# A change to a kernel

A Trainium2 kernel in raw Bass. Each change is traced through the code before it is run; then its result is given, and at the end why.

## The inputs

From the reference program:

~~~python
kernel_name = 'mk_gnn_preln_d1_gnn_r8_7dddfc'
_drawn_inputs = setup_inputs
def setup_inputs(seed: int=0):
    np.random.seed(seed)
    _w = jnp.asarray
    def _rec_inputs():
        import jax
        import jax.numpy as jnp
        _gk = jax.random.key(seed)
        x = -0.0003713 + 1 * jax.random.normal(jax.random.fold_in(_gk, 1), (6250, 256), jnp.float32)
        _s = jax.random.randint(jax.random.fold_in(_gk, 2), (50000,), 0, 6250, jnp.int32)
        _d = jax.random.randint(jax.random.fold_in(_gk, 3), (50000,), 0, 6250, jnp.int32)
        _loop = jnp.arange(6250, dtype=jnp.int32)
        src = jnp.concatenate([_s, _d, _loop])
        dst = jnp.concatenate([_d, _s, _loop])
        _o = jnp.argsort(dst, stable=True)
        src = src[_o]
        dst = dst[_o]
        return (x, src, dst)
    x, src, dst = _rec_inputs()
    def _L0_gnn_setup():
        import jax, jax.numpy as jnp
        import numpy as np
        N, E, D, K, L = (6250, 200000, 256, 4, 2)
        TAU = 1.0
        def _scatter_mean(src, row, num_segments):
            sums = jax.ops.segment_sum(src, row, num_segments=num_segments)
            cnt = jax.ops.segment_sum(jnp.ones((src.shape[0],), dtype=src.dtype), row, num_segments=num_segments)
            return sums / jnp.maximum(cnt, 1.0)[:, None]
        key = jax.random.key(seed)
        k1, k2, k3, k4, k5 = jax.random.split(key, 5)
        x = jax.random.normal(k1, (N, D), dtype=jnp.float32)
        edge_index = jax.random.randint(k2, (2, E), 0, N, dtype=jnp.int64)
        lim_w = float(np.sqrt(6.0 / (2 * D + D)))
        W = jax.random.uniform(k3, (L, K, 2 * D, D), minval=-lim_w, maxval=lim_w, dtype=jnp.float32)
        lim_e = float(np.sqrt(1.0 / D))
        envW = jax.random.uniform(k4, (L, D, K), minval=-lim_e, maxval=lim_e, dtype=jnp.float32)
        envb = jax.random.uniform(k5, (L, K), minval=-lim_e, maxval=lim_e, dtype=jnp.float32)
        return {'x': x, 'edge_index': edge_index, 'W': W, 'envW': envW, 'envb': envb}
    _L0_gnn_all = _L0_gnn_setup()
    _L0_gnn_in = {k: v for k, v in _L0_gnn_all.items() if k in ('W', 'envW', 'envb')}
    del _L0_gnn_all
    return {'x': x, 'src': src, 'dst': dst, 'L0_gnn_W': _L0_gnn_in['W'], 'L0_gnn_envW': _L0_gnn_in['envW'], 'L0_gnn_envb': _L0_gnn_in['envb']}
def setup_inputs(seed=0):
    import zlib
    import numpy as np
    out = dict(_drawn_inputs(seed))
    spreads = {}
    factors = {'L0_gnn_envb': 4.672}
    for name, (base, spread) in spreads.items():
        noise = np.random.default_rng([zlib.crc32(name.encode()), seed]).standard_normal(out[name].shape)
        drawn = base * np.exp(spread * noise) if base else spread * noise
        out[name] = jnp.asarray(drawn.astype(out[name].dtype))
    for name, factor in factors.items():
        out[name] = (out[name] * factor).astype(out[name].dtype)
    return out
~~~

## The kernel

This version passes the check below. Parts that the changes do not touch are left out, as marked.

~~~python
from contextlib import ExitStack
import concourse.bass as bass
from concourse import mybir
P = 128
ALU = mybir.AluOpType
ACT = mybir.ActivationFunctionType
AX = mybir.AxisListType
F32 = mybir.dt.float32
BF16 = mybir.dt.bfloat16
F16 = mybir.dt.float16
I32 = mybir.dt.int32
LN_EPS = 1e-5
NO_NODE = 1 << 20
UT = 4
RU = 8
LOAD = 7
PER_ROUND = 5
WIN = 8
GROUP = 4
LO_BITS = 14
TILE_BITS = 10
def gnn_kernel(nc, x, src, dst, W, envW, envb, out):
    N, D = x.shape
    E = src.shape[0]
    L, K, D2, _ = W.shape
    DC = D // P
    CC = D2 // P
    NB = -(-N // P)
    TAIL = N - (NB - 1) * P
    R = (NB - 1) // (PER_ROUND + 1)
    SPARSE = R * PER_ROUND + 1
    DENSE = R
    R_ALL = (NB - 1) // PER_ROUND
    LAST_ALL = NB - R_ALL * PER_ROUND
    assert SPARSE + DENSE == NB and L == 2 and TAIL < P and PER_ROUND % 2 == 1
    U = -(-E // (P * UT * RU)) * RU
    TURNS_ALL = U // RU
    TILES = U * UT
    PAIRS = TILES // 2
    STREAM = (NB - 1) * (U - 1) + U
    CH = next(c for c in range(1, 99) if PAIRS % c == 0 and PAIRS // c <= P)
    PR = PAIRS // CH
    assert PR % 2 == 0 and UT == 4 and RU == 8 and TILES < (1 << TILE_BITS) and STREAM < (1 << LO_BITS)
# ... lines 44 to 46 left out
    assert PAIRS <= HALF
    WINS = DENSE * (P // WIN)
# ... lines 49 to 51 left out
    SLOTS = RU * UT
    GW = GROUP * WIN
    assert 3 * TILES * 2 <= NB * P
    assert (XG - 2) * LOAD <= min((R - 1) * PER_ROUND, NB - DENSE)
# ... lines 56 to 62 stand in the diff
    ctx = ExitStack()
    def sb(name, shape, dt=F32):
        return ctx.enter_context(nc.sbuf_tensor(name, shape, dt))
    def psum(name, shape):
# ... lines 67 to 69 left out
    def take(eng, s, n=1):
        eng.wait_ge(s, n)
        eng.sem_inc(s, -n)
    with ctx:
# ... lines 74 to 78 left out
        ring = sb("ring", [P, RU, UT, ROW], BF16)
# ... lines 80 to 88 left out
        win_base = sb("win_base", [P, WINS])
        block_base = sb("block_base", [P, NB])
        src_t = sb("src_t", [P, TILES], I32)
        dst_t = sb("dst_t", [P, TILES])
        key_t = sb("key_t", [P, TILES + 2])
        lo_t = sb("lo_t", [P, TILES + 2])
        gather_idx = sb("gather_idx", [P, SLOTS], I32)
        plan = sb("plan", [1, PN], I32)
# ... lines 97 to 107 left out
        mix = sb("mix", [P, D])
# ... lines 109 to 144 left out
        s_gath = [[[sem(f"unit_gathered{l}_{k}_{h}") for h in range(2)] for k in range(RU)] for l in range(L)]
        s_idx = [[sem(f"idx_staged{l}_{h}") for h in range(2)] for l in range(L)]
# ... lines 147 to 151 left out
        s_bready = [sem(f"build_places{j}_ready") for j in range(GROUP)]
        s_bfree = [sem(f"build_places{j}_free") for j in range(GROUP)]
        s_win = [sem(f"window{p}_summed") for p in range(2)]
        s_wfree = [sem(f"window{p}_free") for p in range(2)]
# ... lines 156 to 172 left out
        s_mixfree = sem("products_taken")
# ... lines 174 to 179 left out
        s_zused = sem("dense_sums_taken")
# ... lines 181 to 186 left out
        def gather_first(pool, a, b):
            for s in range(a, b):
                pool.indirect_dma_start(
                    out=ring[:, s // UT, s % UT, 0:3 * D], out_offset=None, in_=zp_dram[0],
                    in_offset=bass.IndirectOffsetOnAxis(ap=src_t[:, s:s + 1], axis=0),
# ... lines 192 to 197 left out
        with edge_ctx:
# ... lines 199 to 214 left out
            NT = NB + WINS + 1
            block_end = ed("block_end", [P, NB])
            win_edge = ed("win_edge", [P, WINS + 1])
            cf = mean[0:1, 0:NT + 2]
            flag = ed("flag", [1, 2])
            all_lo = ed("all_lo", [1, NB])
            lohi = ed("lohi", [1, 2, NB])
# ... lines 222 to 227 stand in the diff
            round_no = ed("round_no", [1, R_ALL + 2])
            compared = w_sb[:].rearrange("p c k o -> p (c k o)")[0:PR, 0:CH * 2 * (WINS + 1)].rearrange(
                "p (c h w) -> p c h w", c=CH, h=2)
            left = ring[:, RU // 2:, :, :].rearrange("p u t r -> p (u t r)").bitcast(F32)[:, 0:2 * 8 * D].rearrange(
                "p (b t d) -> p b t d", b=2, d=D)
            def load_edges(eng, tile_i, array, first, signal):
                n = E - first
                full, rest = divmod(n, 2 * P)
                whole = min(full // PR, CH)
                eng.dma_start(tile_i[:, 0:whole, :], array[first:first + whole * PR * 2 * P].rearrange(
                    "(c p e) -> p c e", p=PR, e=2 * P)).then_inc(signal, 16)
                left = full - whole * PR
                if left:
                    a = first + whole * PR * 2 * P
                    eng.dma_start(tile_i[0:left, whole, :], array[a:a + left * 2 * P].rearrange(
                        "(p e) -> p e", e=2 * P)).then_inc(signal, 16)
                if rest:
                    a = first + full * 2 * P
                    eng.dma_start(tile_i[left:left + 1, whole, 0:rest], array[a:a + rest].rearrange(
                        "(o e) -> o e", o=1)).then_inc(signal, 16)
            def edge_dmas(first):
                full, rest = divmod(E - first, 2 * P)
# ... lines 250 to 254 left out
            with nc.Block() as block:
                @block.sync
                def _(sp):
# ... lines 258 to 290 left out
                def _(pool):
# ... lines 292 to 310 left out
                    count_up(win_edge[:], WIN, WINS + 1, SPARSE * P).then_inc(s_const, 1)
                    count_up(win_base[:], KEYS, WINS, SPARSE * P // WIN * KEYS).then_inc(s_const, 1)
                    count_up(odd_i[:], 0, 1, 0, 1).then_inc(s_const, 1)
                    count_up(all_lo[:], U - 1, NB, 0).then_inc(s_const, 1)
                    count_up(round_no[:], 1, R_ALL + 2, 0).then_inc(s_const, 1)
                    nc.gpsimd.memset(ring[:, 0:RU // 2, :, 3 * D:], 1.0).then_inc(s_const, 1)
                    nc.gpsimd.memset(zp[:, :, 3 * D:], 1.0).then_inc(s_const, 1)
                    nc.gpsimd.memset(key_t[:, TILES:], -1.0).then_inc(s_const, 1)
                    nc.gpsimd.memset(lo_t[:, TILES:], -1.0).then_inc(s_const, 1)
# ... lines 320 to 334 left out
                def _(dve):
                    def settle(ins):
                        ins.then_inc(s_vec, 1)
                        take(dve, s_vec)
# ... lines 339 to 361 left out
                    def compare_firsts():
# ... lines 363 to 367 left out
                        nc.vector.tensor_scalar(even_col[:], odd_i[:], -1.0, 1.0, ALU.mult,
                                                ALU.add).then_inc(s_cmp, 1)
# ... lines 370 to 378 left out
                    def move_turned(i):
                        table, h = (src_t, dst_t)[i // 2], i % 2
                        dve.wait_ge(s_turned, i + 1)
                        nc.vector.tensor_copy(table[:, 0:TILES].rearrange("p (v h) -> p v h", h=2)[:, :, h],
                                              mix_ps[h][:, 0:PAIRS]).then_inc(s_moved, 1)
                    def sum_falls():
# ... lines 385 to 387 left out
                        settle(nc.vector.reduce_sum(falls[:, 0:1], fall, AX.XY))
                        dve.wait_ge(s_far, edge_dmas(2 * P))
                        settle(nc.vector.tensor_tensor(fall, dst_i, far_i, ALU.is_equal))
                        nc.vector.reduce_sum(falls[:, 1:2], fall, AX.XY).then_inc(s_cmp, 1)
                    def make_plan():
                        dve.wait_ge(s_count, 1)
                        settle(nc.vector.tensor_copy(cf, lg_ps[0:1, 0:NT + 2]))
                        hi, wc = cf[:, 0:NB], cf[:, NB:NB + WINS + 1]
                        settle(nc.vector.tensor_tensor(flag[:, 0:1], cf[:, NT:NT + 1], cf[:, NT + 1:NT + 2], ALU.add))
                        settle(nc.vector.tensor_scalar(flag[:, 0:1], flag[:, 0:1], 1.0, None, ALU.min))
                        settle(nc.vector.tensor_scalar(flag[:, 1:2], flag[:, 0:1], -1.0, 1.0, ALU.mult, ALU.add))
                        every, some = flag[:, 0:1], flag[:, 1:2]
                        settle(nc.vector.memset(lohi[:], 0.0))
                        settle(nc.vector.tensor_scalar(lohi[:, 1, :], hi, 1.0, None, ALU.max))
                        settle(nc.vector.tensor_scalar(lohi[:, 0, 1:NB], lohi[:, 1, 0:NB - 1], -1.0, None, ALU.add))
                        nc.vector.tensor_scalar(lohi2[:, 0, :], all_lo[:], every, None, ALU.mult)
                        settle(nc.vector.tensor_scalar(lohi2[:, 1, :], all_lo[:], float(U), every, ALU.add, ALU.mult))
                        settle(nc.vector.scalar_tensor_tensor(out=lohi[:], in0=lohi[:], scalar=some, in1=lohi2[:],
                                                              op0=ALU.mult, op1=ALU.add))
                        settle(nc.vector.tensor_copy(ints[:, :, 0:NB], lohi[:]))
                        settle(nc.vector.tensor_scalar(ints[:, 1, 0:NB], ints[:, 1, 0:NB], LO_BITS, None,
                                                       ALU.logical_shift_left))
                        settle(nc.vector.tensor_tensor(plan[:, BP:BP + NB], ints[:, 0, 0:NB], ints[:, 1, 0:NB],
                                                       ALU.bitwise_or))
                        settle(nc.vector.tensor_scalar(win_f[:, 1, :], wc[:, 1:WINS + 1], 1.0, None, ALU.max))
# ... lines 413 to 418 stand in the diff
                        settle(nc.vector.tensor_tensor(plan[:, WP:WP + WINS], ints[:, 0, :], ints[:, 1, :],
                                                       ALU.bitwise_or))
                        settle(nc.vector.tensor_scalar(plan[:, DM:DM + R_ALL + 2], round_no[:], float(DENSE - 1), None,
                                                       ALU.min))
                        settle(nc.vector.tensor_scalar(turns_f[:, 0:1], every, float(R_ALL - R), float(R), ALU.mult,
                                                       ALU.add))
                        settle(nc.vector.tensor_copy(plan[:, RR:RR + 1], turns_f[:, 0:1]))
                        settle(nc.vector.tensor_scalar(turns_f[:, 0:1], every, float(LAST_ALL - 1), 1.0, ALU.mult,
                                                       ALU.add))
                        settle(nc.vector.tensor_copy(plan[:, LL:LL + 1], turns_f[:, 0:1]))
                        settle(nc.vector.tensor_scalar(turns_f[:, 1:2], lohi[:, 1, SPARSE - 1:SPARSE], some, None,
                                                       ALU.mult))
                        settle(nc.vector.scalar_tensor_tensor(out=turns_f[:, 2:3], in0=lohi[:, 1, NB - 1:NB],
                                                              scalar=every, in1=turns_f[:, 1:2], op0=ALU.mult,
                                                              op1=ALU.add))
                        settle(nc.vector.tensor_scalar(turns_f[:, 3:4], turns_f[:, 2:3], float(RU - 1),
                                                       float(2 * RU), ALU.add, ALU.max))
                        settle(nc.vector.tensor_copy(turns_i[:, 0:1], turns_f[:, 3:4]))
                        settle(nc.vector.tensor_scalar(plan[:, TT:TT + 1], turns_i[:, 0:1], 3, None,
# ... lines 438 to 457 left out
                def _(act):
# ... lines 459 to 476 left out
                def _(pe):
# ... lines 478 to 505 left out
        with main_ctx:
            onehot = mb("onehot", [P, 2, 7, UT, P], BF16)
            counts_sb = mb("counts_sb", [P, NB, P], BF16)
            build_lo = mb("build_lo", [P, GROUP, 2, P], BF16)
            build_key = mb("build_key", [P, GROUP, 2, KEYS], BF16)
            def rounds_of(eng):
                return eng.value_load(plan[0:1, RR:RR + 1], min_val=R, max_val=R_ALL)
            def lasts_of(eng):
                return eng.value_load(plan[0:1, LL:LL + 1], min_val=1, max_val=LAST_ALL)
            def sparse_block(eng, r, i):
                return nc.s_assert_within(eng.snap(r * PER_ROUND + i), 0, NB - 1,
                                          skip_runtime_bounds_check_because="rounds * blocks_per_round < NB")
            ORDER = PER_ROUND + 1
            def block_of(eng, r, dn, k):
                if k < PER_ROUND:
                    return sparse_block(eng, r, k)
                if k == PER_ROUND:
                    return eng.snap(dn + SPARSE)
                return sparse_block(eng, r, k - 1)
            def dense_no(eng, r):
                return eng.value_load(plan[0:1, bass.ds(r + DM, 1)], min_val=0, max_val=DENSE - 1)
            def units_of(eng, blk):
                packed = eng.value_load(plan[0:1, bass.ds(blk + BP, 1)], min_val=1 << LO_BITS,
                                        max_val=(STREAM << LO_BITS) + STREAM)
                lo = nc.s_assert_within(eng.snap(packed % (1 << LO_BITS)), 0, STREAM - 1,
                                        skip_runtime_bounds_check_because="packed so")
                hi = nc.s_assert_within(eng.snap(packed >> LO_BITS), 1, STREAM,
                                        skip_runtime_bounds_check_because="packed so")
                return lo, hi
            def unit_no(u):
# ... lines 536 to 541 stand in the diff
                        use(i)
                        if i == 1:
                            between()
                with eng.Else():
                    use(0)
                    for i in range(1, STRAIGHT - 1):
# ... lines 548 to 557 stand in the diff
                    "(t p) d -> p t d", p=P)).then_inc(s_zload[g], 16)
            with nc.Block() as block:
                @block.gpsimd
                def _(pool):
                    turns = pool.value_load(plan[0:1, TT:TT + 1], min_val=2, max_val=-(-STREAM // RU))
                    nc.gpsimd.memset(ring[:, RU // 2:, :, 3 * D:], 1.0).then_inc(s_ones, 1)
                    for l in range(L):
# ... lines 565 to 568 left out
                        with pool.Fori(0 if l else 1, turns) as turn:
                            for k in range(RU):
                                if k % (RU // 2) == 0:
                                    take(pool, s_idx[l][k // (RU // 2)], 16)
                                take(pool, s_free[l])
                                for t in range(UT):
                                    s = k * UT + t
                                    pool.indirect_dma_start(
                                        out=ring[:, k, t, 0:3 * D], out_offset=None, in_=zp_dram[l],
                                        in_offset=bass.IndirectOffsetOnAxis(ap=gather_idx[:, s:s + 1], axis=0),
                                    ).then_inc(s_gath[l][k][t // 2], 16)
                @block.sync
                def _(sp):
                    turns = sp.value_load(plan[0:1, TT:TT + 1], min_val=2, max_val=-(-STREAM // RU))
                    half = SLOTS // 2
                    for l in range(L):
                        if l:
                            with sp.Fori(0, rounds_of(sp)) as _:
                                take(sp, s_zkept)
                                take(sp, s_zused)
# ... lines 589 to 595 left out
                        with sp.Fori(0, turns) as turn:
                            after = sp.snap((turn + 1) % TURNS_ALL)
                            for k in range(RU):
                                for h in range(2):
                                    sp.wait_ge(s_gath[l][k][h], turn * 32 + 32)
                                sp.sem_inc(s_landed[l], 1)
                                if k % (RU // 2) == RU // 2 - 1:
                                    h = k // (RU // 2)
                                    sp.dma_start(gather_idx[:, h * half:(h + 1) * half],
                                                 src_t[:, bass.ds(after * SLOTS + h * half, half)]).then_inc(
# ... lines 606 to 609 left out
                def _(dve):
                    rounds = rounds_of(dve)
                    def settle(ins):
                        ins.then_inc(s_vec, 1)
                        take(dve, s_vec)
                    for h in range(2):
                        dve.sem_inc(s_ohf[h], 1)
                    for j in range(GROUP):
                        dve.sem_inc(s_bfree[j], 1)
                    dve.sem_inc(s_mixfree, 1)
                    others_from = [dve.alloc_register(f"others_from{h}") for h in range(2)]
                    others_to = [dve.alloc_register(f"others_to{h}") for h in range(2)]
                    def compare(h, u, place):
                        first = dve.snap((u % U) * UT)
                        return nc.vector.tensor_tensor(
                            onehot[:, h, place, :, :], nodes[:, h, :].unsqueeze(1).to_broadcast([P, UT, P]),
                            dst_t[:, bass.ds(first, UT)].unsqueeze(2).to_broadcast([P, UT, P]),
                            ALU.is_equal)
                    def compare_rest(h):
                        start, end = dve.snap(others_from[h]), dve.snap(others_to[h])
                        with dve.If(start < end):
# ... lines 631 to 641 stand in the diff
                        head_units(dve, n, use, lambda: None)
                        more_units(dve, n, use)
                        compare(h, lo, 0).then_inc(s_ohset, 1)
                        dve.reg_mov(others_from[h], lo + PLACES)
                        dve.reg_mov(others_to[h], hi)
                    def window_tiles(dn, g, j):
                        w = dve.snap(dn * (NG * GROUP) + (g * GROUP + j))
                        packed = dve.value_load(plan[0:1, bass.ds(w + WP, 1)], min_val=1 << TILE_BITS,
                                                max_val=(TILES << TILE_BITS) + TILES)
                        lo = nc.s_assert_within(dve.snap(packed % (1 << TILE_BITS)), 0, TILES - 1,
                                                skip_runtime_bounds_check_because="packed so")
                        hi = nc.s_assert_within(dve.snap(packed >> TILE_BITS), 1, TILES,
                                                skip_runtime_bounds_check_because="packed so")
                        return w, lo, hi
                    def tile_keys(w, j, t):
                        take(dve, s_bfree[j])
                        for v in range(2):
                            nc.vector.tensor_scalar(build_lo[:, j, v, :], lo16[:], lo_t[:, bass.ds(t + v, 1)],
                                                    None, ALU.is_equal)
                            ins = nc.vector.tensor_scalar(build_key[:, j, v, :], key16[:],
# ... lines 662 to 672 stand in the diff
                                                                   skip_runtime_bounds_check_because="below hi"))
                    def make_keys():
                        room = counts_sb[:].rearrange("p c n -> p (c n)").bitcast(I32)
                        t_n, t_a, t_b = [room[:, i * TILES:(i + 1) * TILES] for i in range(3)]
# ... lines 677 to 679 left out
                        settle(nc.vector.scalar_tensor_tensor(out=key_t[:, 0:TILES], in0=t_a, scalar=float(KEYS),
                                                              in1=t_b, op0=ALU.mult, op1=ALU.add))
                        nc.vector.tensor_scalar(t_a, src_t[:], P - 1, None, ALU.bitwise_and)
                        settle(nc.vector.tensor_scalar(t_n, src_t[:], 7, None, ALU.logical_shift_right))
                        nc.vector.scalar_tensor_tensor(out=key_t[:, 0:TILES], in0=t_n, scalar=float(WIN),
                                                       in1=key_t[:, 0:TILES], op0=ALU.mult, op1=ALU.add)
                        settle(nc.vector.tensor_copy(lo_t[:, 0:TILES], t_a))
                    def keep_z(blk, par):
                        whole = zp[:, bass.ds(blk, 1), :]
                        settle(nc.vector.tensor_tensor(rest[:], whole[:, :, 0:D], whole[:, :, D:2 * D], ALU.add))
                        nc.vector.tensor_tensor(z_in[:, par, :], rest[:], whole[:, :, 2 * D:3 * D],
                                                ALU.add).then_inc(s_zin, 1)
# ... lines 692 to 697 left out
                    def take_logits(l):
                        take(dve, s_logit)
                        settle(nc.vector.tensor_tensor(logits[:], lg_ps[:, 0:K], bias[:, l * K:(l + 1) * K], ALU.add))
                        nc.vector.tensor_reduce(negmax[:], logits[:], AX.X, ALU.max, negate=True).then_inc(s_nmax, 1)
# ... lines 702 to 705 left out
                    def combine(l):
                        take(dve, s_zs)
                        for k in range(K):
# ... lines 709 to 711 left out
                            ins = nc.vector.scalar_tensor_tensor(
                                out=mix[:], in0=mix_ps[i][:, j:j + D], scalar=wts[:, k:k + 1], in1=mix[:],
                                op0=ALU.mult, op1=ALU.add)
# ... lines 715 to 718 left out
                        if l == L - 1:
                            take(dve, s_over)
                            dve.sem_inc(s_mixfree, 1)
                            take(dve, s_xin, 16)
                            take(dve, s_ofree)
                            nc.vector.scalar_tensor_tensor(out=z_out[:], in0=mix[:], scalar=0.0, in1=x_in[:],
# ... lines 725 to 731 stand in the diff
                        nc.vector.tensor_tensor(parts[:, 2 * D:3 * D], rest[:], parts[:, D:2 * D],
                                                ALU.subtract).then_inc(s_lo, 1)
                    lasts = lasts_of(dve)
                    for l in range(L):
# ... lines 736 to 775 stand in the diff
                        def last():
                            take_logits(l)
                            take_weights()
                            combine(l)
                            if first:
                                split()
                        last()
                        with dve.If(lasts > 1):
# ... lines 784 to 790 stand in the diff
                                take_mean(0)
                                last()
                @block.scalar
                def _(act):
                    rounds = rounds_of(act)
                    act.sem_inc(s_zfs, 16)
                    act.sem_inc(s_hls, 16)
                    act.sem_inc(s_out, 16)
                    act.sem_inc(s_ast, 16)
                    for p in range(2):
                        act.sem_inc(s_wfree[p], 1)
                    def move_windows(dn, g, which):
                        if g == 0 and which[0] == 0:
                            take(act, s_ast, 16)
                        for j in which:
# ... lines 806 to 811 left out
                            act.sem_inc(s_wfree[j % 2], 1)
                        if g == NG - 1 and which[-1] == GROUP - 1:
                            act.dma_start(a_dram[bass.ds(dn, 1), :, :].rearrange("o p e -> p (o e)"),
                                          counts_sb[:].rearrange("p c n -> p (c n)")).then_inc(s_ast, 16)
                    def load_counts(dn):
                        act.dma_start(counts_sb[:].rearrange("p c n -> p (c n)"),
                                      a_dram[bass.ds(dn, 1), :, :].rearrange("o p e -> p (o e)")).then_inc(s_ald, 16)
# ... lines 819 to 821 left out
                    def fetch(blk, par, what):
                        if what == "z":
                            to, table, signal = z_in[:, par, :], z1_dram, s_zfetch[par]
                            act.dma_start(to, table[bass.ds(blk * P, P), :]).then_inc(signal, 16)
                            return
                        with act.If(blk < NB - 1):
                            whole = nc.s_assert_within(blk, 0, NB - 2,
                                                       skip_runtime_bounds_check_because="just compared")
                            act.dma_start(x_in[:], x[bass.ds(whole * P, P), :]).then_inc(s_xin, 16)
                        with act.Else():
                            act.dma_start(x_in[0:TAIL, :], x[(NB - 1) * P:N, :]).then_inc(s_xin, 16)
                    def weigh(l, par, meanwhile=lambda: None):
# ... lines 834 to 838 left out
                        nc.scalar.activation(mix[:], z_in[:, par, :], ACT.Copy, scale=wts[:, K:K + 1]).then_inc(s_zs, 1)
                        if l == L - 1:
                            take(act, s_out, 16)
                            act.sem_inc(s_ofree, 1)
# ... lines 843 to 848 stand in the diff
                            nc.scalar.activation(parts[:, 0:D], mix[:], ACT.Relu).then_inc(s_hi, 1)
                    def finish(l, blk):
                        if l < L - 1:
                            take(act, s_lo)
                            act.dma_start(zp_dram[l + 1][bass.ds(blk * P, P), :],
                                          parts[:]).then_inc(s_hls, 16)
                            act.dma_start(z1_dram[bass.ds(blk * P, P), :], z_out[:]).then_inc(s_zfs, 16)
                        else:
                            take(act, s_res)
                            with act.If(blk < NB - 1):
                                whole = nc.s_assert_within(blk, 0, NB - 2,
                                                           skip_runtime_bounds_check_because="just compared")
                                act.dma_start(out[bass.ds(whole * P, P), :], z_out[:]).then_inc(s_out, 16)
# ... lines 862 to 865 left out
                    for l in range(L):
                        first = l == 0
                        if not first:
                            take(act, s_zfs, 16)
                            take(act, s_hls, 16)
                            act.sem_inc(s_z1[0], 1)
                            act.sem_inc(s_z1[1], 1)
                            fetch(act.snap(rounds * 0), 0, "z")
# ... lines 874 to 880 left out
                        with act.Fori(0, rounds) as r:
                            dn = dense_no(act, r)
                            dn1 = dense_no(act, r + 1)
                            for k in range(ORDER):
                                blk = block_of(act, r, dn, k)
                                if not first:
                                    fetch(block_of(act, r, dn, k + 1), (k + 1) % 2, "z")
# ... lines 888 to 893 left out
                                if first and k < NG:
                                    weigh(l, k % 2, lambda: move_windows(dn, k, (0,)))
                                    move_windows(dn, k, (1, 2, 3))
                                    if k == NG - 1:
                                        act.sem_inc(s_built, 1)
# ... lines 899 to 903 left out
                                if first and k == 0:
                                    act.sem_inc(s_zkept, 1)
# ... lines 906 to 914 left out
                        with act.If(lasts > 1):
                            with act.Fori(1, lasts) as i:
                                blk = nc.s_assert_within(act.snap(rounds * PER_ROUND + i), 0, NB - 1,
# ... lines 918 to 924 left out
                def _(pe):
# ... lines 926 to 937 left out
                    def header(blk, into):
                        def bounds():
                            into["lo"], into["hi"] = units_of(pe, blk)
                        def count():
                            into["n"] = pe.snap(into["hi"] - into["lo"])
                            into["at"] = [pe.snap(into["lo"] % RU)]
                        def places(a, b):
                            for i in range(a, b):
                                into["at"].append(pe.snap((into["lo"] + i) % RU))
                        return [bounds, count, lambda: places(1, 3), lambda: places(3, PLACES)]
                    def whole_header(blk):
                        into = {}
                        for step in header(blk, into):
                            step()
                        return into
                    def sparse_sum(l, head, h, bank, between):
                        def add(at, place):
                            if place:
                                take(pe, s_landed[l])
                            if place == PLACES:
                                take(pe, s_ohr)
                            for t in range(UT):
                                rows = ring[:, bass.ds(at, 1), t, :]
                                mm = pe.matmul(agg_ps[:, bank, 0:D + 1], onehot[:, h, place, t, :],
                                               rows[:, :, 2 * D:3 * D + 1], start=place == 0 and t == 0, stop=True,
                                               skip_group_check=True)
                                if t == 0 and place:
                                    mm.then_inc(s_free[l], 1)
                                for part in range(2):
                                    mm = pe.matmul(agg_ps[:, bank, 0:D], onehot[:, h, place, t, :],
                                                   rows[:, :, part * D:(part + 1) * D], start=False, stop=True,
                                                   skip_group_check=True)
                            if place == PLACES:
                                mm.then_inc(s_ohf[h], 1)
                        def add_unit(i):
# ... lines 973 to 982 stand in the diff
                                pe.wait_ge(s_zload[g], 16)
                            take(pe, s_ald, 16)
                        else:
# ... lines 986 to 993 left out
                                between()
                    def sums_over():
                        pe.transpose(lg_ps[:, P:2 * P], ident[:], ident[:]).then_inc(s_agg, 1)
# ... lines 997 to 1003 stand in the diff
                            take(pe, s_bready[j])
                            for v in range(2):
                                mm = pe.matmul(win_ps[p][:, 0:KEYS], build_lo[:, j, v, :], build_key[:, j, v, :],
# ... lines 1007 to 1015 stand in the diff
                        take(pe, s_mixfree)
                        for c in range(DC):
                            mm = pe.matmul(lg_ps[:, 0:K], turned[:, 0, c, :], envw_sb[:, l, c, :], start=(c == 0),
                                           stop=(c == DC - 1))
                            if c == 0 and more:
# ... lines 1021 to 1029 stand in the diff
                                w = w_sb[:, (1 - what) * DC + c, :, :].rearrange("p k o -> p (k o)")
                                mm = pe.matmul(mix_ps[i][:, :], turned[:, what, c, :], w[:, i * HALF:(i + 1) * HALF],
                                               start=n == 0, stop=n == 3)
                                if summed is not None:
                                    mm.then_inc(summed, 1)
                                    summed = None
                                if n == 3:
# ... lines 1037 to 1045 stand in the diff
                    lasts = lasts_of(pe)
                    pe.wait_ge(s_ones, 1)
                    for l in range(L):
                        first = l == 0
                        if not first:
                            pe.sem_inc(s_free[l], RU)
# ... lines 1052 to 1054 left out
                        with pe.Fori(0, rounds) as r:
                            dn = dense_no(pe, r)
                            head = whole_header(block_of(pe, r, dn, 1))
                            for k in range(ORDER):
                                bank = (k + 1) % 2
                                if k == PER_ROUND - 1:
                                    dense_sum(l, bank, lambda: turn(l, k % 2))
                                else:
                                    sparse_sum(l, head, (k + 1) % 2 if k < PER_ROUND else 0, bank,
                                               lambda: turn(l, k % 2))
                                into, steps = {}, ()
                                if k < ORDER - 1 and k + 2 != PER_ROUND:
                                    steps = header(block_of(pe, r, dn, k + 2), into)
                                tail(l, (dn, k) if first and k < NG else None, True, steps)
                                head = into
                        turn(l, 0)
                        tail(l, None, False)
                        with pe.If(lasts > 1):
                            with pe.Fori(1, lasts) as i:
                                blk = nc.s_assert_within(pe.snap(rounds * PER_ROUND + i), 0, NB - 1,
                                                         skip_runtime_bounds_check_because="the last blocks by edge")
                                sparse_sum(l, whole_header(blk), 0, 0, lambda: None)
# ... lines 1077 to 1080 left out
def kernel(**inputs):
# ... lines 1082 to 1086 left out
    for name in _INS:
        a = np.ascontiguousarray(inputs[name])
        arrays[f"in_{name}"] = a
        args.append(nc.dram_tensor(f"in_{name}", a.shape, mybir.dt.from_np(a.dtype), kind="ExternalInput").ap())
# ... lines 1091 to 1094 left out
~~~

## The check

Each version is built for the chip and then run in the instruction-level simulator with its race detector on. The run must end, and the outputs must be finite and agree with the reference within bounds. A version can fail by a data race, a semaphore race, a deadlock, NaN or inf, wrong values, a read of memory that it has not written, or a refusal by the build. The simulator fills memory that was never written with NaN and refuses most reads of bytes that still belong to an earlier tile. The race detector takes semaphore waits and drains, with what follows from them, as order. Queue order serves between TensorE's matmuls and transposes, except in the row-tile case below; on another engine it does not order a compute instruction's write after an earlier compute instruction's read, whatever the distance. It also counts as data races, when nothing orders them, two engines on one PSUM bank and 32-partition quadrant, reads included; two matmuls from different row tiles of one tiling mode into one bank and quadrant; and two Pool instructions in which different Q7 cores both read or both write the same 16 partitions, the cores being counted from each operand's start partition. A wait on an engine's compute instruction covers its earlier compute instructions. Most reads of SBUF or PSUM bytes last written under another tensor's name are refused, padding included.

## Change 1, to the kernel above

~~~diff
--- before.py
+++ after.py
@@ -56,7 +56,8 @@
     NG = P // GW
     assert NG < PER_ROUND
     BP, WP, WN, DM = 0, NB + 1, NB + 1 + WINS, NB + 1 + 2 * WINS
-    RR = DM + R_ALL + 2
+    WX = DM + R_ALL + 2
+    RR = WX + WINS // GROUP
     TT = RR + 1
     LL = TT + 1
     PN = LL + 1
@@ -222,6 +223,7 @@
             lohi2 = ed("lohi2", [1, 2, NB])
             win_f = z_in[0:1, :, 0:WINS]
             win_n = mix[0:1, 0:WINS]
+            most = mix[0:1, WINS:WINS + WINS // GROUP]
             ints = ed("ints", [1, 2, WINS], I32)
             turns_f = ed("turns_f", [1, 4])
             turns_i = ed("turns_i", [1, 2], I32)
@@ -413,6 +415,9 @@
                         settle(nc.vector.tensor_scalar(win_f[:, 0, :], wc[:, 0:WINS], -1.0, 0.0, ALU.add, ALU.max))
                         settle(nc.vector.tensor_tensor(win_n, win_f[:, 1, :], win_f[:, 0, :], ALU.subtract))
                         nc.vector.tensor_copy(plan[:, WN:WN + WINS], win_n)
+                        settle(nc.vector.tensor_reduce(most, win_n.rearrange("o (g j) -> o g j", j=GROUP), AX.X,
+                                                       ALU.max))
+                        nc.vector.tensor_copy(plan[:, WX:WX + WINS // GROUP], most)
                         settle(nc.vector.tensor_copy(ints[:], win_f))
                         settle(nc.vector.tensor_scalar(ints[:, 1, :], ints[:, 1, :], TILE_BITS, None,
                                                        ALU.logical_shift_left))
@@ -536,6 +541,7 @@
                 return nc.s_assert_within(u, 0, STREAM - 1,
                                           skip_runtime_bounds_check_because="lo <= unit < hi <= stream")
             STRAIGHT, PLACES = 4, 6
+            assert PLACES == STRAIGHT + 2
             def head_units(eng, n, use, between):
                 with eng.If(n >= STRAIGHT):
                     for i in range(STRAIGHT):
@@ -548,10 +554,12 @@
                         with eng.If(n > i):
                             use(i)
                     between()
-            def more_units(eng, n, use):
-                for i in range(STRAIGHT, PLACES):
-                    with eng.If(n > i):
-                        use(i)
+            def more_units(eng, n, use, others=lambda: None):
+                with eng.If(n > STRAIGHT):
+                    use(STRAIGHT)
+                    with eng.If(n > STRAIGHT + 1):
+                        use(STRAIGHT + 1)
+                        others()
             def reload_rows(eng, g):
                 a, b = xrange(g)
                 eng.dma_start(zp[:, a:b, 0:3 * D], zp_dram[1][a * P:b * P, :].rearrange(
@@ -631,11 +639,13 @@
                             with dve.Fori(start, end) as u:
                                 take(dve, s_ohf[h])
                                 compare(h, unit_no(u), PLACES).then_inc(s_ohr, 1)
-                    def compare_block(blk, h):
+                    def bounds(blk):
+                        lo, hi = units_of(dve, blk)
+                        return blk, lo, hi, dve.snap(hi - lo)
+                    def compare_block(head, h):
+                        blk, lo, hi, n = head
                         settle(nc.vector.tensor_scalar(nodes[:, h, :], node0[:], block_base[:, bass.ds(blk, 1)], None,
                                                        ALU.add))
-                        lo, hi = units_of(dve, blk)
-                        n = dve.snap(hi - lo)
                         def use(i):
                             if i:
                                 compare(h, unit_no(lo + i), i)
@@ -662,11 +672,8 @@
                                                           win_base[:, bass.ds(w, 1)],
                                                           key_t[:, bass.ds(t + v, 1)], ALU.add, ALU.is_equal)
                         ins.then_inc(s_bready[j], 1)
-                    def first_keys(dn, g, j):
-                        w, lo, hi = window_tiles(dn, g, j)
-                        tile_keys(w, j, lo)
-                    def other_keys(dn, g, j):
-                        w, lo, hi = window_tiles(dn, g, j)
+                    def other_keys(tiles, j):
+                        w, lo, hi = tiles
                         with dve.If(lo + 2 < hi):
                             with dve.Fori(lo + 2, hi, 2) as t:
                                 tile_keys(w, j, nc.s_assert_within(t, 0, TILES - 1,
@@ -725,7 +732,6 @@
                                                            op0=ALU.max, op1=ALU.add).then_inc(s_res, 1)
                     def split():
                         take(dve, s_hi)
-                        dve.sem_inc(s_mixfree, 1)
                         settle(nc.vector.scalar_tensor_tensor(out=rest[:], in0=mix[:], scalar=0.0,
                                                               in1=parts[:, 0:D], op0=ALU.max, op1=ALU.subtract))
                         settle(nc.vector.tensor_copy(parts[:, D:2 * D], rest[:]))
@@ -736,40 +742,43 @@
                         first = l == 0
                         if first:
                             keep_z(0, 0)
-                        compare_block(0, 0)
+                        compare_block(bounds(0), 0)
                         compare_rest(0)
-                        compare_block(1, 1)
+                        compare_block(bounds(1), 1)
                         if first:
                             make_keys()
                         take_mean(0)
                         with dve.Fori(0, rounds) as r:
                             dn = dense_no(dve, r)
                             for k in range(ORDER):
+                                build = first and k < NG
                                 if k != PER_ROUND - 1:
                                     compare_rest((k + 1) % 2 if k < PER_ROUND else 0)
+                                tiles = []
+                                if build:
+                                    for j in range(GROUP):
+                                        tiles.append(window_tiles(dn, k, j))
+                                        tile_keys(tiles[j][0], j, tiles[j][1])
+                                head = None
                                 if k < PER_ROUND - 2:
-                                    compare_block(sparse_block(dve, r, k + 2), k % 2)
+                                    head = bounds(sparse_block(dve, r, k + 2))
                                 elif k == PER_ROUND - 1:
-                                    compare_block(sparse_block(dve, r, PER_ROUND), 0)
+                                    head = bounds(sparse_block(dve, r, PER_ROUND))
+                                if first and k:
+                                    split()
+                                if head:
+                                    compare_block(head, k % 2 if k < PER_ROUND - 2 else 0)
                                 elif k == PER_ROUND:
                                     with dve.If(r + 1 < rounds):
-                                        compare_block(sparse_block(dve, r, PER_ROUND + 1), 1)
-                                build = first and k < NG
-                                if first and k:
-                                    split()
-                                if build:
-                                    for j in range(GROUP):
-                                        first_keys(dn, k, j)
+                                        compare_block(bounds(sparse_block(dve, r, PER_ROUND + 1)), 1)
                                 take_mean((k + 1) % 2)
-                                if first and k == PER_ROUND - 1:
-                                    dve.sem_inc(s_zused, 1)
                                 take_logits(l)
                                 if first:
                                     keep_z(block_of(dve, r, dn, k + 1), (k + 1) % 2)
                                 take_weights()
                                 if build:
                                     for j in range(GROUP):
-                                        other_keys(dn, k, j)
+                                        other_keys(tiles[j], j)
                                 combine(l)
                             if first:
                                 split()
@@ -784,7 +793,7 @@
                             with dve.Fori(1, lasts) as i:
                                 blk = nc.s_assert_within(dve.snap(rounds * PER_ROUND + i), 0, NB - 1,
                                                          skip_runtime_bounds_check_because="the last blocks by edge")
-                                compare_block(blk, 0)
+                                compare_block(bounds(blk), 0)
                                 if first:
                                     keep_z(blk, 0)
                                 compare_rest(0)
@@ -843,6 +852,7 @@
                     def begin(l):
                         if l < L - 1:
                             take(act, s_over)
+                            act.sem_inc(s_mixfree, 1)
                             take(act, s_zfs, 16)
                             take(act, s_hls, 16)
                             nc.scalar.activation(z_out[:], mix[:], ACT.Relu)
@@ -973,10 +983,11 @@
                             add(head["at"][i], i)
                         take(pe, s_ohset)
                         head_units(pe, head["n"], add_unit, between)
-                        more_units(pe, head["n"], add_unit)
-                        with pe.If(head["n"] > PLACES):
-                            with pe.Fori(head["lo"] + PLACES, head["hi"]) as u:
-                                add(pe.snap(unit_no(u) % RU), PLACES)
+                        def others():
+                            with pe.If(head["n"] > PLACES):
+                                with pe.Fori(head["lo"] + PLACES, head["hi"]) as u:
+                                    add(pe.snap(unit_no(u) % RU), PLACES)
+                        more_units(pe, head["n"], add_unit, others)
                     def dense_sum(l, bank, between):
                         if l:
                             for g in range(XG):
@@ -997,7 +1008,10 @@
                     def window_tiles(dn, g, j):
                         w = pe.snap(dn * (NG * GROUP) + (g * GROUP + j))
                         return pe.value_load(plan[0:1, bass.ds(w + WN, 1)], min_val=1, max_val=TILES)
-                    def window(j, n):
+                    def most_tiles(dn, g):
+                        return pe.value_load(plan[0:1, bass.ds(pe.snap(dn * NG + (g + WX)), 1)], min_val=1,
+                                             max_val=TILES)
+                    def window(dn, g, j, most):
                         p = j % 2
                         take(pe, s_wfree[p])
                         def trip(first):
@@ -1007,9 +1021,11 @@
                                                start=first and v == 0, stop=True, skip_group_check=True)
                             mm.then_inc(s_bfree[j], 1)
                         trip(True)
-                        with pe.If(n > 2):
-                            with pe.Fori(2, n, 2) as _:
-                                trip(False)
+                        with pe.If(most > 2):
+                            n = window_tiles(dn, g, j)
+                            with pe.If(n > 2):
+                                with pe.Fori(2, n, 2) as _:
+                                    trip(False)
                         return s_win[p]
                     def tail(l, build, more, steps=()):
                         take(pe, s_T)
@@ -1021,9 +1037,8 @@
                                 mm.then_inc(s_agg, 1)
                         mm.then_inc(s_logit, 1)
                         pe.wait_ge(s_w[l], 16 * CC)
-                        steps, summed, tiles = list(steps), None, None
+                        steps, summed, most = list(steps), None, None
                         window_at = {1: 0, 3: 1, 4: 2, 5: 3}
-                        next_at = {0: 0, 1: 1, 3: 2, 4: 3}
                         step_at = {2: 1, 6: 3} if build else {0: 1, 2: 1, 4: 1, 6: 1}
                         for i in range(2):
                             for n, (what, c) in enumerate(((0, 0), (0, 1), (1, 0), (1, 1))):
@@ -1037,9 +1052,9 @@
                                     mm.then_inc(s_half[i], 1)
                                 place = 4 * i + n
                                 if build and place in window_at:
-                                    summed = window(window_at[place], tiles)
-                                if build and place in next_at:
-                                    tiles = window_tiles(*build, next_at[place])
+                                    summed = window(*build, window_at[place], most)
+                                if build and place == 0:
+                                    most = most_tiles(*build)
                                 for _ in range(step_at.get(place, 0)):
                                     if steps:
                                         steps.pop(0)()
~~~

### Trace

1. The hunks in order.
 - Plan layout: a field `WX` of `WINS // GROUP` ints goes in and `RR` shifts.
 - Scratch: `most` is cut out of `mix`.
 - `make_plan`: a max-reduce into `most`, then a copy to `plan`.
 - `more_units`: the two Ifs become nested and gain an `others` hook.
 - `bounds`/`compare_block`: the reads of lo and hi move into a separate head.
 - Keys: `first_keys` goes and `other_keys` takes stored registers.
 - `split`: loses `dve.sem_inc(s_mixfree, 1)`.
 - DVE round loop: first keys and `split` come before `compare_block`; `dve.sem_inc(s_zused, 1)` at `first and k == PER_ROUND - 1` goes.
 - DVE last loop: calls `bounds(blk)`.
 - ACT `begin`: gains `act.sem_inc(s_mixfree, 1)` after `take(act, s_over)`.
 - PE: `others` nested, `most_tiles`, `window` loading its count only if `most > 2`, and `tail` loading `most` at place 0.

2. Plan sizes. N=6250 gives NB=49, R=48//6=8, DENSE=8, SPARSE=41, and 41+8=49. WINS=8·16=128, GROUP=4, NG=128/32=4. The new field has 32 ints. PE reads `dn * NG + (g + WX)`: dn=0,g=0 gives WX+0; dn=3,g=2 gives WX+14; dn=7,g=3 gives WX+31. The window index dn·16+g·4+j divided by 4 is the same group number. R_ALL=48//5=9, and `RR = WX + 32` does not overlap. The indices fit.

3. Is `most` written and ordered properly? `mix[0:1, 128:160]` lies inside D=256 columns, beside `win_n` at 0:128. `win_n` is settled before the reduce, and the reduce is settled before its copy. The copy into `plan` carries no increment, but the following `settle(nc.vector.tensor_copy(ints[:], win_f))` is a later DVE instruction whose wait covers it. The values are small fp32 integers in an SBUF operand, legal for Vector. Each group is contiguous, so the reduction over X gives 32 values. This closes.

4. Does skipping `n` under `most > 2` change PE trips? With n=1 or 2, DVE runs one `tile_keys` per window and PE one `trip(True)`. With n=5, DVE runs t=lo, lo+2, lo+4 and PE runs the first trip plus the Fori at 2 and 4: three each. As most ≥ n, the outer If is true whenever n>2. In a group with counts 5,1,1,1 the inner If still excludes the short windows. `most` is set at place 0 and first used at place 1. No mismatch.

5. Nested unit Ifs. PLACES=6, STRAIGHT=4. n=4 does neither; n=5 does unit 4; n=6 does 4 and 5; n=9 also runs the Fori for three more. `n > 6` implies `n > 5`, so moving the PE overflow loop inside loses no unit. DVE passes no `others` and keeps its own `compare_rest`. The counts stay matched.

6. Heads on DVE, PER_ROUND=5. k=0,1,2: block k+2 with h=k%2. k=3: none. k=4: block 5 with h=0. k=5: `head` is None, so the `elif` compares block 6 of the round into h=1 when another round follows. These match the old choices. A pending `others_from[h]` is consumed by `compare_rest` before that h is overwritten, since the rest call still comes first.

7. Can the earlier `tile_keys` block? For k=0 of round 0 the four `s_bfree` were set to 1. For k=1 they need PE's trips in tail 0. Those windows stand at places 1,3,4,5, and the half at place 7 comes after them. DVE has already passed `combine(l)` for tail 0, which consumes those halves. So the tokens arrive without help from the coming `split`. Later trips of a long window are fed by `other_keys` before `combine`, still in place. No cycle there.

8. `s_mixfree` in layer 0. Formerly `split` took `s_hi` and then incremented. Now ACT increments after `take(act, s_over)`. PE takes one per tail in `take(pe, s_mixfree)`; each block gives one from `begin`, plus the initial one. The products in `mix_ps` are consumed by DVE in `combine`, and its end is what the name `s_over` points to; the line signalling it is left out. ACT's next reads are of `mix` in SBUF, not `mix_ps`. Layer 1 keeps `dve.sem_inc(s_mixfree, 1)` after its own `s_over` take. No shortage of tokens; no fault is shown.

9. `split` earlier. It needs `s_hi`, which comes from ACT's `begin` after `s_over`, `s_zfs` and `s_hls`; none of these printed waits requires the compare that DVE now delays. It writes `rest` and `parts`, while `compare_block` touches `nodes` and `onehot`. `keep_z`, which also writes `rest`, still comes afterwards. The final subtract into `parts` reads `rest` without a settle, but `compare_block` begins with a settled instruction, and later settles precede `keep_z`. At k=3 and k=5 `take_mean` and `take_logits` intervene, and the latter settles. This order holds.

10. `s_zused`. Who increments it after the change? The removed line was `if first and k == PER_ROUND - 1: dve.sem_inc(s_zused, 1)`: once a round, 8 in layer 0. The consumer is unchanged: at l=1, `with sp.Fori(0, rounds_of(sp)) as _:` does `take(sp, s_zkept)` and `take(sp, s_zused)`. `take` is `wait_ge(s, 1)` then a decrement. The diff adds no increment of `s_zused` anywhere. ACT's `act.sem_inc(s_zkept, 1)` is a different semaphore. In the printed code the only `s_zused` producer is gone.

11. Following it with numbers: `s_zused` starts at 0. SP ends its layer-0 turns, enters l=1, may take the first `s_zkept`, then waits for `s_zused >= 1`. The old code supplied 8 for 8 rounds (R_ALL=9 for 9 in the all-by-edge case). The new code supplies 0. SP never reaches the work behind that loop, including the index staging and its layer-1 turns, which alone issue `s_landed[1]`. PE's layer-1 sums `take(pe, s_landed[l])`, and so stop too. Even without dependents, SP's own stream cannot end. An increment in an omitted line would have been surplus to the removed one; none is seen, and none is assumed.

12. Weighing: plan field, trip counts, key order and the `s_mixfree` move all close. The removed `s_zused` increment leaves a wait without a producer on every schedule, at the start of layer 1. The forecast is a hang.

Verdict before the run: it deadlocks (chance of passing: 5 in 100).

### Result

The version deadlocked.

~~~text
DeadlockException: Deadlock detected!
simulate(): machine quiescent with 5 timeline(s) still parked — deadlock:
  The program has branches, so an instruction said to be still to come may never run.
  Core 0: SP is stuck at I-1119 (EventSemaphore, just before kernel.py:565): dense_sums_taken (Sem223) is 0 and must be >= 1. Nothing found on this core adds to it.
  Core 0: DVE is stuck at I-4592 (EventSemaphore, just before kernel.py:701): sums_ready (Sem201) is 0 and must be >= 1. PE I-15523 (Matmult, kernel.py:1007) would add 1, but comes 270 instructions after I-14581, where PE is stuck; 7 more instructions would add to it.
  Core 0: PE is stuck at I-14581 (EventSemaphore, just before kernel.py:533): units_landed1 (Sem177) is 0 and must be >= 1. SP I-1145 (EventSemaphore) would add 1, but comes 15 instructions after I-1119, where SP is stuck; 7 more instructions would add to it.
  Core 0: PL is stuck at I-921 (EventSemaphore, just before kernel.py:584): idx_staged1_0 (Sem174) is 0 and must be >= 16. SP I-1130 (DMACopy, kernel.py:602) would add 16, but comes 9 instructions after I-1119, where SP is stuck; 1 more instruction would add to it.
  Core 0: ACT is stuck at I-6491 (EventSemaphore, just before kernel.py:830): z_and_mean_turned (Sem206) is 0 and must be >= 1. PE I-15755 (Matmult, kernel.py:946) would add 1, but comes 338 instructions after I-14581, where PE is stuck; 12 more instructions would add to it.
~~~

## Trying a fix

Steps 10 and 11 found this fault: `dense_sums_taken` (Sem223), which is 0 with nothing adding to it, is `s_zused`, and SP stops on it at I-1119. PE, PL, DVE and ACT wait behind SP. The removed increment belongs after `take_mean` at `k == PER_ROUND - 1`.

~~~diff
--- before.py
+++ after.py
@@ -773,4 +773,6 @@
                                         compare_block(bounds(sparse_block(dve, r, PER_ROUND + 1)), 1)
                                 take_mean((k + 1) % 2)
+                                if first and k == PER_ROUND - 1:
+                                    dve.sem_inc(s_zused, 1)
                                 take_logits(l)
                                 if first:
~~~

Each layer-0 round again gives one `s_zused`, 8 in all or 9 by edge, matching SP's takes before the layer-1 loads. The increment stands behind the same `take_mean` as before, so its order after the dense sum is kept. The hang may have hidden a race from the moved `split` or `s_mixfree`, whose partner lines are partly left out; the trace closed both, so a pass is likely. Chance of passing: 88 in 100.

The patched version passed the check.

The run confirms that one increment per layer-0 round clears the hang and that no hidden fault shows in the simulator; the patched version was not run on a chip. The patch cures the fault, adds no order beyond the old code's, and gives up only the removal of that increment. The forecast's "the trace closed both" leans, for `s_mixfree`, on step 8, which read the left-out line signalling `s_over` by its name. That the restored increment comes after the dense sum rests on `take_mean`, whose body is left out too.

## Why change 1 failed

The deciding rule is the code's own `take`: it waits for at least 1, then subtracts 1, so each pass needs one increment of its own. Before the change, DVE's increment after `take_mean` matched SP's takes round for round.

On a chip (not run) the same wait could never be met; the Trainium skill's page "Debugging Trainium Hangs" names unsatisfiable semaphore waits as a usual cause of kernel hangs.

The trace in hindsight. The forecast before the first run was right, by the right cause. Steps 10 and 11 decided it, and their counts hold against the code.

Step 8 rested partly on a left-out line: the one that signals `s_over`, judged by its name. The patched version keeps the moved `s_mixfree` increment, the nested Ifs, the `WX` field and the earlier `split`, so its pass settles those doubts for the simulator, though no run tested any of them alone. Step 10's open point, an unseen increment in an omitted line, is settled by "Nothing found on this core adds to it".

To carry over. When a change deletes an increment of a semaphore, search every engine's stream, later layers included, for the waits on that semaphore, and recount the increments against what those waits need and take away.
